# A change to a kernel

A Trainium2 kernel in raw Bass. Each change is traced through the code before it is run; then its result is given, and at the end why.

## The inputs

From the reference program:

~~~python
kernel_name = 'mk_xattn_ffn_d2_seqx_r4_3f2755'
~~~

The reference program's inputs, by name, type and shape:

~~~text
x: float32 [16, 128, 512]
ctx_2048: float32 [16, 128, 512]
L0_xattn_w_in: float32 [384, 128]
L0_xattn_b_in: float32 [384]
L0_xattn_w_out: float32 [128, 128]
L0_xattn_b_out: float32 [128]
L0_xattn_w_ct: float32 [128, 128]
L0_xattn_b_ct: float32 [128]
L0_ffn_weight1: bfloat16 [1408, 512]
L0_ffn_weight2: bfloat16 [1408, 512]
L0_ffn_weight3: bfloat16 [512, 1408]
L1_xattn_wq: float32 [512, 512]
L1_xattn_bq: float32 [512]
L1_xattn_wkv: float32 [1024, 512]
L1_xattn_bkv: float32 [1024]
L1_xattn_wp: float32 [512, 512]
L1_xattn_bp: float32 [512]
L1_ffn_gate_w: float32 [32, 512]
L1_ffn_bias: float32 [32]
L1_ffn_w_gate: float32 [32, 256, 512]
L1_ffn_w_up: float32 [32, 256, 512]
L1_ffn_w_down: float32 [32, 512, 256]
L1_ffn_sg: float32 [256, 512]
L1_ffn_su: float32 [256, 512]
L1_ffn_sd: float32 [512, 256]
~~~

## The kernel

This version passes the check below. Parts that the changes do not touch are left out, as marked.

~~~python
import math
from contextlib import ExitStack
import concourse.bass as bass
from concourse import mybir
ALU = mybir.AluOpType
ACT = mybir.ActivationFunctionType
AX = mybir.AxisListType
F32 = mybir.dt.float32
F16 = mybir.dt.float16
BF16 = mybir.dt.bfloat16
U32 = mybir.dt.uint32
P = 128
NB, S, D = 16, 128, 512
# ... lines 14 to 16 left out
BAND = 64
WIN = P + 2 * BAND
QT = D // P
# ... lines 20 to 49 left out
def phase_layer0_attention(nc, T, I):
# ... lines 51 to 58 left out
    ident, identb = T["ident"], T["identb"]
# ... lines 60 to 67 left out
    mask = sb("band_mask", [P, 2, WIN], BF16)
# ... lines 69 to 77 left out
    va = sb("v_ones", [P, 2, QT, H0, 2 * D0], F32)
    mx = sb("row_max", [P, 2, 4 * QT], F32)
    mparts = sb("max_parts", [16, 2, P], BF16)
    pt = sb("probs_t", [P, 8, 2 * WIN - BAND], F32)
    oc = sb("o_cols", [P, D], F32)
    rs = sb("o_recip", [P, 16], F32)
    on = sb("o_rows", [P, QT, H0 * D0], F32)
# ... lines 85 to 91 left out
    sca = sb("sc_blocks", [SBP, 3, 2, BLK], BF16)
    scf = sb("sc_work", [SBP, 3, 2, BLK], F32)
    sums = sb("sc_sums", [P, 3], F32)
    mean = sb("sc_mean", [P, 3], BF16)
    am = sb("sc_am", [SBP, 3, 2], F32)
    qf = sb("sc_qf", [SBP, 3, 2], BF16)
    rqf = sb("sc_rqf", [SBP, 3, 2], F32)
    scb = sb("sc_bf", [SBP, 3, 2, BLK], BF16)
    lvl = sb("nf4_scaled", [P, 2, CH], BF16)
    above = sb("nf4_above", [P, 2, NLV, CH], F16)
    ident16 = sb("ident_f16", [P, P], F16)
    half16 = sb("nf4_half_step", [P, NLV - NDV, P], F16)
    cut = sb("nf4_sign_at", [P, NLV - NDV], F32)
    nmr = sb("neg_mean_rstd", [P, NB, 1], F32)
    rsum = sb("row_sum", [P, NB, 1], F32)
    negmean = sb("neg_mean", [P, NB, 1], F32)
    sqsum = sb("square_sum", [P, NB, 1], F32)
    unread = sb("unread", [P, 2, D], BF16)
    fold = sb("nf4_fold", [P, MBLK // P // 2, BLK], BF16)
    masked = sb("masked_scores", [P, 2, 2, WIN], BF16)
    ones = T["ones"]
    M = [ctx.enter_context(nc.psum_tensor(f"ps_max{k}", [P, 2, WIN], F32)) for k in range(2)]
    SP = [ctx.enter_context(nc.psum_tensor(f"ps_sc{k}", [P, 2, WIN], F32)) for k in range(2)]
    O = ctx.enter_context(nc.psum_tensor("ps_o", [P, D], F32))
    NF = ctx.enter_context(nc.psum_tensor("ps_nf4", [P, CH], F32))
    G = [ctx.enter_context(nc.psum_tensor(f"ps_g{k}", [P, D], F32)) for k in range(2)]
    dr_parts = [nc.dram_tensor(f"dr_parts{k}", [2, 2, 3, P // 2, D], BF16).ap() for k in range(2)]
    dr_max = nc.dram_tensor("dr_max", [4, 2, 16, P], BF16).ap()
    dr_sc = nc.dram_tensor("dr_sc", [3, MBLK], BF16).ap()
    dr_rep = nc.dram_tensor("dr_rep", [3, MBLK], BF16).ap()
    s_w, s_wo, s_wn = dma_sem("a_weights"), dma_sem("a_weights_out"), [dma_sem(f"a_nf4_in{m}") for m in range(3)]
    s_x = [dma_sem(f"a_xin{k}") for k in range(len(X_AT) - 1)]
    s_scw, s_scr, s_repw, s_repr = (dma_sem(n) for n in ("a_sc_wr", "a_sc_rd", "a_rep_wr", "a_rep_rd"))
    s_pw = [[dma_sem(f"a_parts_wr{k}{g}") for g in range(2)] for k in range(2)]
    s_ld = [dma_sem("a_stack_g0"), dma_sem("a_stack_g1")]
    s_mw, s_mw0, s_mr0 = dma_sem("a_max_wr"), dma_sem("a_first_max_wr"), dma_sem("a_first_max_rd")
    s_mr = [dma_sem("a_max_rd0"), dma_sem("a_max_rd1")]
    s_ctx = [dma_sem("a_ctx0"), dma_sem("a_ctx1")]
    s_c, s_cx, s_ko, s_sc = sem("a_const"), sem("a_const_pool"), sem("a_k_ones"), sem("a_sc")
    s_st, s_mv, s_std, s_rstd = sem("a_bn"), sem("a_mv"), sem("a_std"), sem("a_rstd")
    s_sum, s_nf = sem("a_sc_sum"), sem("a_nf4")
    s_abs, s_fold, s_am = sem("a_nf4_magnitudes"), sem("a_nf4_fold"), sem("a_block_max")
    s_rs1, s_rs2 = sem("a_row_sum"), sem("a_square_sum")
    s_sg, s_cut, s_nmr = sem("a_nf4_sign"), sem("a_nf4_sign_at"), sem("a_neg_mean_rstd")
    s_i16, s_lv, s_ab, s_lm, s_nw = sem("a_ident_f16"), sem("a_nf4_scaled"), sem("a_nf4_above"), sem("a_nf4_mm"), sem("a_nf4_done")
    s_xn, s_proj, s_p1, s_res, s_p2, s_p3 = (sem(n) for n in
        ("a_xn", "a_proj", "a_part1", "a_resid", "a_part2", "a_part3"))
    s_vp, s_v = sem("a_v_proj"), sem("a_v")
    s_smax, s_mx, s_mT, s_mp = sem("a_smax"), sem("a_max"), sem("a_max_t"), sem("a_max_parts")
    s_s, s_e, s_pv = sem("a_scores"), sem("a_exp"), sem("a_pv")
# ... lines 142 to 147 stand in the diff
    def batches(e, body):
        for b in range(2):
            body(0, b, b, b == 0, False, False)
        with nc.Fori(1, NB // 2 - 1, engines=[e.engine], hint_back_edge=True) as j:
            for b in range(2):
                body(j, 2 * j + b, b, False, False, False)
        for b in range(2):
            body(NB // 2 - 1, NB - 2 + b, b, False, True, b == 1)
    def kept(kp):
        return (BAND, 2 * WIN) if kp == 0 else (0, 2 * WIN - BAND)
    def chunk_cols(qt):
        lo, hi = max(0, qt * P - BAND), min(D, qt * P + P + BAND)
        return lo, hi, lo - (qt * P - BAND)
    blocks = [(0, 8), (1, 8), (2, 22)]
    PRODUCTS = [(qst, 0, [(0, 0, 2), (2, 0, 3), (5, 0, 1)]), (kst, 1, [(0, 0, 3), (3, 0, 1), (4, 0, 2)])]
    NF_INC = 5
    MEAN_AT = D - 4
    NSG = NLV - NDV
    nb = CH // BLK
    blocked = lambda t: t.rearrange("p (n k) -> p n k", k=BLK)
    columns = lambda m: blocked(wn[:, bass.ds(m * CH, CH)])
    of_block = lambda t, m: t[:, bass.ds(m * nb, nb)].rearrange("p (n o) -> p n o", o=1).broadcast_to((P, nb, BLK))
    SIGN_AT = [[[8], [9, 10], [], [], [], [11], [12], [13, 14]], [[8], [9], [10], [], [11], [12], [13], [14]]]
    MCOL = MBLK * BLK // P
    MNB = MBLK // P
    PIECES = [(m, lo, lo + MNB // 2, fold[:]) for m in (1, 2) for lo in (0, MNB // 2)]
    def load_x(e, k):
        lo, hi = X_AT[k:k + 2]
        e.dma_start(x[:, lo:hi, :], I["x"][lo:hi].rearrange("b s d -> s b d")).then_inc(s_x[k], 16)
    with nc.Block() as block:
        @block.sync
        def _(sp):
            load_x(sp, 0)
            sp.dma_start(w_in[:], I["w_in_t"].rearrange("e (c o) -> e c o", c=3)).then_inc(s_w, 16)
            sp.dma_start(bias[:, 0:3], I["b_in"]).then_inc(s_w, 16)
            sp.dma_start(bv_row[:], row(I["b_in_row"][2 * P:3 * P])).then_inc(s_w, 16)
            load_x(sp, 1)
            sp.dma_start(bias[:, 3:4], I["b_out"]).then_inc(s_wo, 16)
            sp.dma_start(bias[:, 4:5], I["b_ct"]).then_inc(s_wo, 16)
            sp.dma_start(w_out[:], I["w_out_t"]).then_inc(s_wo, 16)
            sp.dma_start(w_ct[:], I["w_ct"]).then_inc(s_wo, 16)
            def write_parts(i, b):
                sp.wait_ge(s_p1, 2 * i + 2)
                sp.wait_ge(s_p2, 2 * i + 2)
                sp.wait_ge(s_p3, 2 * i + 2)
                for g in range(2):
                    sp.dma_start(dr_parts[b][g].rearrange("a c r t -> r (a c) t"), parts[64 * g:64 * g + 64].rearrange("p a c t -> p (a c) t")).then_inc(s_pw[b][g], 16)
            def load_stack(i, b, g, n):
                sp.wait_ge(s_pw[b][g], n)
                for stack, src, slots in PRODUCTS:
# ... lines 198 to 200 left out
            def max_out(b, g, u):
                sp.wait_ge(s_mp, 2 * u + 2)
                sp.dma_start(dr_max[2 * b + g].rearrange("c a t -> a c t"), mparts[:]).then_inc(s_mw, 16)
# ... lines 204 to 211 left out
            def body(j, i, b, first, last, final):
# ... lines 213 to 218 left out
                if not final:
# ... lines 220 to 223 left out
                if not final:
# ... lines 225 to 230 left out
        def _(pool):
            for m in (ident, identb):
# ... lines 233 to 235 left out
            for m in (ident, identb):
                pool.affine_select(out=m[:], in_=m[:], compare_op=ALU.not_equal, fill=1.0, base=0,
                                   pattern=[[-1, P]], channel_multiplier=1).then_inc(s_cx, 1)
            pool.affine_select(out=mask[:], in_=mask[:], compare_op=ALU.is_ge, fill=NEG, base=0,
                               pattern=[[0, 2], [1, WIN]], channel_multiplier=-1).then_inc(s_cx, 1)
            pool.wait_ge(s_cx, 6)
            pool.affine_select(out=mask[:], in_=mask[:], compare_op=ALU.is_ge, fill=NEG, base=2 * BAND,
                               pattern=[[0, 2], [-1, WIN]], channel_multiplier=1).then_inc(s_cx, 1)
# ... lines 244 to 270 left out
            pool.wait_ge(s_mp, 2)
            pool.dma_start(dr_max[0].rearrange("c a t -> a c t"), mparts[:]).then_inc(s_mw0, 16)
# ... lines 273 to 284 left out
        def _(act):
# ... lines 286 to 292 left out
            def first_part(i, b, k):
                act.wait_ge(s_proj, 2 * i + 1 + k)
                if k == 0 and (not isinstance(i, int) or i > 0):
                    for g in range(2):
                        act.wait_ge(s_pw[1 - b][g], (8 * (i - b) + 16) if b else 8 * i)
                act.activation(parts[:, k, 0, :], G[k][:], ACT.Identity, bias=bias[:, k:k + 1]).then_inc(s_p1, 1)
# ... lines 299 to 319 left out
            def ot_copy(i):
                act.wait_ge(s_ob, i + 1)
                ge(act, s_op, i)
                act.activation(ot[:], G[1][:], ACT.Copy).then_inc(s_otc, 1)
            def relu(i):
                act.wait_ge(s_op, i + 1)
                ge(act, s_y, i)
                act.activation(ro[:], G[0][:], ACT.Relu, bias=bias[:, 3:4]).then_inc(s_ro, 1)
# ... lines 328 to 364 left out
            def body(j, i, b, first, last, final):
                if isinstance(i, int) and i == 1:
# ... lines 367 to 371 left out
                    for k in SIGN_AT[0][c]:
                        nf4_sign(2 * i, 0, k)
                    if c == 2 and not first:
                        o_copy(2 * i - 1, 1)
                    if c in (2, 6) and first:
                        magnitudes(0 if c == 2 else 1)
                    if c in (2, 3) and not last:
                        first_part(i + 2, b, c - 2)
                    if c in (4, 5) and not last:
                        second_part(i + 2, c - 4)
                for c in range(8):
                    exps(2 * i + 1, c)
                    for k in SIGN_AT[1][c]:
                        nf4_sign(2 * i + 1, 1, k)
                    if c in (2, 6) and first:
                        magnitudes(2 if c == 2 else 3)
                    if c == 1 and not first:
                        ot_copy(i - 1)
                    if c == 3:
                        o_copy(2 * i, 0)
                    if c == 4 and not first:
                        relu(i - 1)
            batches(act, body)
            o_copy(2 * NB - 1, 1)
            for k in range(NDV, NLV - 2):
                nf4_sign(NCH - 1, 0, k)
            ot_copy(NB - 1)
            for k in range(NLV - 2, NLV):
                nf4_sign(NCH - 1, 0, k)
            relu(NB - 1)
        @block.tensor
        def _(pe):
            pe.wait_ge(s_w, 16 * 3)
            pe.wait_ge(s_cx, 7)
            pe.wait_ge(s_c, 3)
            def proj(i, b, k):
                if k == 0:
                    pe.wait_ge(s_xn, i + 1)
                pe.matmul(G[k][:], w_in[:, k, :], xn[:, b, :], start=True, stop=True).then_inc(s_proj, 1)
            def proj_v(i, b):
                for t in range(QT):
                    mm = pe.matmul(G[0][:, t * P:(t + 1) * P], xn[:, b, t * P:(t + 1) * P], w_in[:, 2, :], start=True, stop=True)
                mm.then_inc(s_vp, 1)
            def smax(u, b, g, c):
                hp, qt = c // QT, c % QT
                lo, hi, off = chunk_cols(qt)
                m = M[c % 2]
                ge(pe, s_mx, 8 * u + c - 1)
                for k in range(2):
                    h = 4 * g + 2 * hp + k
# ... lines 422 to 430 stand in the diff
                ge(pe, s_e, 8 * u + c - 1)
                s = SP[c % 2]
                a, z = kept(kp)
                pe.matmul(s[:].rearrange("p a w -> p (a w)")[:, a:z], identb[:],
                          mask[:].rearrange("p a w -> p (a w)")[:, a:z], start=True, stop=False)
                for k in range(2):
                    kt = 2 * kp + k
                    lo, hi, off = chunk_cols(kt)
                    mm = pe.matmul(s[:, k, off:off + hi - lo], kst[0:98, b, h, kt * P:(kt + 1) * P],
                                   qst[0:98, b, h, lo:hi], start=False, stop=(k == 1))
                mm.then_inc(s_s, 1)
            def pv(u, b, g, kp):
                pe.wait_ge(s_e, 8 * u + 4 * kp + 4)
                if kp == 0:
                    ge(pe, s_oc, u)
                for k in range(2):
                    kt = 2 * kp + k
                    lo, hi, off = chunk_cols(kt)
                    for j in range(4):
                        mm = pe.matmul(O[32 * j:32 * j + 32, lo:hi], va[:, b, kt, 4 * g + j, :],
                                       pt[:, 4 * kp + j, k * WIN + off - kept(kp)[0]:k * WIN + off - kept(kp)[0] + hi - lo],
                                       start=(kt == 0), stop=(kt == QT - 1), skip_group_check=True)
                mm.then_inc(s_pv, 1)
            def o_turn(u):
                pe.wait_ge(s_oc, u + 1)
                for t in range(QT):
                    mm = pe.transpose(G[0][:, t * P:(t + 1) * P], oc[:, t * P:(t + 1) * P], ident[:])
                mm.then_inc(s_oT, 1)
            def o_back(i):
                pe.wait_ge(s_on, 2 * i + 2)
                for t in range(QT):
                    mm = pe.transpose(G[1][:, t * P:(t + 1) * P], on[:, t, :], ident[:])
                mm.then_inc(s_ob, 1)
            def out_proj(i):
                pe.wait_ge(s_otc, i + 1)
                pe.wait_ge(s_on, 2 * i + 2)
                pe.matmul(G[0][:], w_out[:], ot[:], start=True, stop=True).then_inc(s_op, 1)
            def ct(i):
                pe.wait_ge(s_y, i + 1)
                pe.matmul(G[1][:], w_ct[:], yy[:], start=True, stop=True).then_inc(s_ct, 1)
            def nf4_sum(m, g, ks):
                pe.wait_ge(s_ab, NF_INC * m + NF_INC)
                if ks[0] == 0:
                    ge(pe, s_nw, m)
                if NDV in ks:
                    pe.wait_ge(s_sg, NSG * m + NSG)
                for k in ks:
                    mm = pe.matmul(NF[:], ident16[:] if k < NDV else half16[:, k - NDV, :], above[:, g, k, :], start=(k == 0), stop=(k == NLV - 1), skip_group_check=True)
                if ks[-1] == NLV - 1:
                    mm.then_inc(s_lm, 1)
            NF_KS = [0, 2, 4, 6] + list(range(8, NLV))
            NF_AT = [[], [0, 2], [4, 6], [8], [9, 10], [11], [12, 13], [14]]
            def nf4_mean(lo, hi):
                pe.wait_ge(s_sum, 2 * min(lo, 1) + 1)
                pe.matmul(G[0][:, MEAN_AT + lo:MEAN_AT + hi], ones[0:SBP, :], sums[0:SBP, lo:hi], start=True, stop=True).then_inc(s_sum, 1)
            for i in range(2):
                if i == 1:
                    pe.wait_ge(s_v, 1)
                    pe.wait_ge(s_p1, 2)
                    pe.wait_ge(s_res, 2)
                for k in range(2):
                    proj(i, i, k)
                if i == 0:
                    pe.wait_ge(s_p1, 1)
                    pe.wait_ge(s_res, 1)
                    proj_v(0, 0)
            for g in range(2):
                if g == 0:
                    pe.wait_ge(s_res, 4)
                    pe.wait_ge(s_p1, 4)
                pe.wait_ge(s_ld[g], 96)
# ... lines 502 to 508 stand in the diff
                for c in range(8):
# ... lines 510 to 516 stand in the diff
                            pe.wait_ge(s_mr0, 16)
# ... lines 518 to 527 stand in the diff
                        nf4_sum(2 * i - 1, 1, NF_AT[c])
                    if c == 1 and not last:
                        if not first:
                            pe.wait_ge(s_on, 2 * i - 1)
                        else:
# ... lines 533 to 539 stand in the diff
                            pe.wait_ge(s_p1, 2 * i + 5)
                            pe.wait_ge(s_res, 2 * i + 5)
                        else:
                            pe.wait_ge(s_on, 2 * i - 1)
                        proj_v(i + 1, 1 - b)
                    if c == 5:
                        pv(2 * i, b, 0, 0)
                    if c == 6 and not first:
                        if not final:
                            pe.wait_ge(s_v, i + 2)
                        else:
                            pe.wait_ge(s_on, 2 * i - 1)
                        o_turn(2 * i - 1)
                for c in range(8):
                    if c == 0:
# ... lines 555 to 560 stand in the diff
                    scores(2 * i + 1, b, 1, c)
                    if c == 1:
                        if not last:
# ... lines 564 to 586 stand in the diff
                    if c == 5:
                        pv(2 * i + 1, b, 1, 0)
                    if c == 6:
                        if first:
# ... lines 591 to 598 stand in the diff
                        ct(i - 1)
            pe.wait_ge(s_i16, 1 + NSG)
            pe.wait_ge(s_ko, 1)
            pe.wait_ge(s_wo, 16 * 4)
            batches(pe, body)
            i = NB - 1
            pv(2 * i + 1, 1, 1, 1)
            pe.wait_ge(s_on, 2 * i + 1)
            o_turn(2 * i + 1)
            nf4_sum(NCH - 2, 1, NF_KS)
            pe.wait_ge(s_x1, i)
            o_back(i)
            out_proj(i)
            nf4_sum(NCH - 1, 0, NF_KS)
            ct(i)
        @block.vector
        def _(dve):
            dve.memset(T["eps"][:], EPS).then_inc(s_c, 1)
            dve.memset(ones[:], 1.0).then_inc(s_c, 1)
            dve.memset(va[:], 1.0).then_inc(s_c, 1)
            def row_stats(lo, hi):
                for b in range(lo, hi):
                    dve.wait_ge(s_x[[k for k in range(len(X_AT) - 1) if X_AT[k] <= b][-1]], 16)
                    layer_norm_stats(dve, x, b, stats, mv, s_st, s_mv)
            def row_scale(k, lo, hi):
                dve.wait_ge(s_std, k + 2)
                dve.reciprocal(rstd[:, lo:hi], std[:, lo:hi]).then_inc(s_rstd, 1)
                dve.wait_ge(s_rstd, k + 1)
                mean = mv[:, lo:hi, 0:1] if k < 2 else negmean[:, lo:hi]
                dve.scalar_tensor_tensor(out=nmr[:, lo:hi], in0=mean, scalar=-1.0 if k < 2 else 1.0, in1=rstd[:, lo:hi],
                                         op0=ALU.mult, op1=ALU.mult).then_inc(s_nmr, 1)
            row_stats(0, 2)
            row_scale(0, 0, 2)
            def norm_x(i, b):
                ge(dve, s_proj, 2 * i - 2)
                ge(dve, s_vp, i - 1)
                dve.tensor_scalar(xn[:, b, :], x[:, i, :], mv[:, i, 0:1], rstd[:, i, :],
                                  ALU.subtract, ALU.mult).then_inc(s_xn, 1)
            def resid_part(i, k):
                dve.wait_ge(s_p1, 2 * i + k + 1)
                ge(dve, s_p3, 2 * i + k - 1)
                dve.scalar_tensor_tensor(out=resid[:, k, :], in0=G[k][:], scalar=bias[:, k:k + 1],
                                         in1=parts[:, k, 0, :], op0=ALU.add, op1=ALU.subtract).then_inc(s_res, 1)
            def third_part(i, k):
                dve.wait_ge(s_p2, 2 * i + k + 1)
                dve.tensor_tensor(parts[:, k, 2, :], resid[:, k, :], parts[:, k, 1, :], ALU.subtract).then_inc(s_p3, 1)
            def gated(i, b):
                dve.wait_ge(s_ro, i + 1)
                dve.wait_ge(s_ctx[b], 8 * (i - b) + 16)
                ge(dve, s_ct, i)
                dve.tensor_tensor(yy[:], ro[:], ctx_sb[:, b, :], ALU.mult).then_inc(s_y, 1)
            def v_copy(i, b):
                dve.wait_ge(s_vp, i + 1)
                ge(dve, s_pv, 4 * i - 4)
                dve.tensor_tensor(va[:, b, :, :, 0:D0], G[0][:].rearrange("p (t h d) -> p t h d", t=QT, d=D0),
                                  bv_row[:].rearrange("p (o h d) -> p o h d", o=1, d=D0).broadcast_to((P, QT, H0, D0)),
                                  ALU.add).then_inc(s_v, 1)
            def take_max(u, g, c):
                hp, qt = c // QT, c % QT
                lo, hi, off = chunk_cols(qt)
                dve.wait_ge(s_smax, 8 * u + c + 1)
                if c == 0:
                    ge(dve, s_mT, u - 1)
                ge(dve, s_mx, 8 * u + c - 1)
                dve.nop(nofuse=True)
                for k in range(2):
                    at = 8 * hp + QT * k + qt
# ... lines 666 to 681 stand in the diff
                o4 = G[0][:].rearrange("p (a w) -> p a w", w=2 * D0)
                dve.wait_ge(s_oT, u + 1)
                ge(dve, s_on, u)
                dve.reciprocal(rs[:].rearrange("p (a o) -> p a o", o=1), o4[:, :, D0:D0 + 1]).then_inc(s_rs, 1)
                dve.wait_ge(s_rs, u + 1)
                if g == 0:
                    ge(dve, s_ob, i)
                dve.tensor_tensor(on[:, :, 64 * g:64 * g + 64].rearrange("p t (h d) -> p t h d", d=D0),
                                  o4[:, :, 0:D0].rearrange("p (t h) d -> p t h d", t=QT),
                                  rs[:].rearrange("p (t h o) -> p t h o", t=QT, o=1).broadcast_to((P, QT, 4, D0)),
                                  ALU.mult).then_inc(s_on, 1)
            def add_x(i):
                dve.wait_ge(s_ct, i + 1)
                dve.scalar_tensor_tensor(out=x[:, i, :], in0=G[1][:], scalar=bias[:, 4:5], in1=x[:, i, :],
                                         op0=ALU.add, op1=ALU.add).then_inc(s_x1, 1)
            norm_x(0, 0)
            norm_x(1, 1)
            row_stats(2, 4)
            dve.wait_ge(s_cx, 7)
            dve.tensor_copy(ident16[:], ident[:]).then_inc(s_i16, 1)
            for k in range(NDV, NLV):
                dve.tensor_scalar(half16[:, k - NDV, :], ident[:], (LEVELS[k + 1] - LEVELS[k]) / 2, None, ALU.mult).then_inc(s_i16, 1)
                dve.memset(cut[:, k - NDV:k - NDV + 1], -between(STEPS[k])).then_inc(s_cut, 1)
            resid_part(0, 0)
            resid_part(0, 1)
            third_part(0, 0)
            third_part(0, 1)
            v_copy(0, 0)
            def block_max(j):
                m, lo, hi, buf = PIECES[j]
                dve.wait_ge(s_abs, j + 1)
                for t, k in enumerate((BLK // 2, BLK // 4, BLK // 8)):
                    dve.tensor_tensor(buf[:, :, 0:k], buf[:, :, 0:k], buf[:, :, k:2 * k], ALU.max).then_inc(s_fold, 1)
                    dve.wait_ge(s_fold, 3 * j + t + 1)
                dve.tensor_reduce(sc1[:, m * MNB + lo:m * MNB + hi], buf[:, :, 0:BLK // 8], AX.X, ALU.max).then_inc(s_am, 1)
            n = [0]
            def chain(op):
                n[0] += 1
                op.then_inc(s_nf, 1)
                dve.wait_ge(s_nf, n[0])
            def block_recip(lo, hi):
                at = slice(lo * MNB, hi * MNB)
                dve.wait_ge(s_am, 1 if lo == 0 else 5)
                chain(dve.tensor_scalar(rsc1[:, at], sc1[:, at], TINY, None, ALU.max))
                chain(dve.reciprocal(rsc1[:, at], rsc1[:, at]))
            def block_sums(lo, hi):
                dve.wait_ge(s_scr, 16 if lo == 0 else 32)
                dve.tensor_reduce(sums[0:SBP, lo:hi], sca[:, lo:hi].rearrange("p m s k -> p m (s k)"), AX.X, ALU.add).then_inc(s_sum, 1)
            def block_mean(lo, hi):
                dve.wait_ge(s_sum, 2 * min(lo, 1) + 2)
                chain(dve.tensor_scalar(mean[:, lo:hi], G[0][:, MEAN_AT + lo:MEAN_AT + hi], 1.0 / MBLK, None, ALU.mult))
            def block_scales(lo, hi):
                k = hi - lo
                a, f, c, q, rq, t = scb[:, lo:hi], scf[:, lo:hi], sca[:, lo:hi], qf[:, lo:hi], rqf[:, lo:hi], am[:, lo:hi]
                mean_of = mean[0:SBP, lo:hi].rearrange("p (m a b) -> p m a b", a=1, b=1).broadcast_to((SBP, k, 2, BLK))
                bc = lambda v: v.rearrange("p m (s o) -> p m s o", o=1).broadcast_to((SBP, k, 2, BLK))
                chain(dve.tensor_tensor(a, c, mean_of, ALU.subtract))
                chain(dve.tensor_reduce(t, a, AX.X, ALU.max, apply_absolute_value=True))
                chain(dve.reciprocal(t, t))
                chain(dve.tensor_scalar(q, t, 128.0, None, ALU.mult))
                chain(dve.reciprocal(rq, q))
                chain(dve.tensor_tensor(a, a, bc(q), ALU.mult))
                chain(dve.tensor_scalar(f, a, RND, None, ALU.add))
                chain(dve.tensor_scalar(f, f, -RND, 127.0, ALU.add, ALU.min))
                chain(dve.tensor_scalar(f, f, -128.0, None, ALU.max))
                chain(dve.tensor_tensor(a, f, bc(rq), ALU.mult))
                dve.tensor_tensor(a, a, mean_of, ALU.add).then_inc(s_sc, 1)
            dve.wait_ge(s_wn[0], 16)
            dve.tensor_reduce(sc1[:, 0:MNB], blocked(wn[:, 0:MCOL]), AX.X, ALU.max, apply_absolute_value=True).then_inc(s_am, 1)
            resid_part(1, 0)
            resid_part(1, 1)
            third_part(1, 0)
# ... lines 754 to 760 stand in the diff
            block_sums(0, 1)
            block_recip(0, 1)
            def nf4_scale(m, g):
                ge(dve, s_ab, NF_INC * (m - 1))
                ge(dve, s_sg, NSG * (m - 1))
                dve.scalar_tensor_tensor(out=blocked(lvl[:, g, :]), in0=columns(m), scalar=-TINY, in1=of_block(rsc1, m),
                                         op0=ALU.add, op1=ALU.mult).then_inc(s_lv, 1)
            def nf4_compare(m, g, c):
                if c == 0:
                    dve.wait_ge(s_lv, m + 1)
                    ge(dve, s_lm, m - 1)
                if c < 4:
                    for k in range(2 * c, 2 * c + 2):
                        op = dve.tensor_scalar(above[:, g, k, :], lvl[:, g, :], STEPS[k], LEVELS[k + 1] - LEVELS[k], ALU.is_gt, ALU.mult)
                    op.then_inc(s_ab, 1)
                if c == 4:
                    dve.wait_ge(s_ab, NF_INC * m + 4)
                    dve.tensor_tensor(above[:, g, 0:8:2, :], above[:, g, 0:8:2, :], above[:, g, 1:8:2, :], ALU.add).then_inc(s_ab, 1)
            def nf4_weight(m):
                dve.wait_ge(s_lm, m + 1)
                dve.wait_ge(s_repr, 16 if isinstance(m, int) and m < 2 else 48)
                dve.scalar_tensor_tensor(out=columns(m), in0=blocked(NF[:]), scalar=SIGN_BASE, in1=of_block(rep, m),
                                         op0=ALU.add, op1=ALU.mult).then_inc(s_nw, 1)
            nf4_scale(0, 0)
            block_mean(0, 1)
            def body(j, i, b, first, last, final):
                second = isinstance(i, int) and i == 1
# ... lines 788 to 795 stand in the diff
                        v_copy(i + 1, 1 - b)
                    if c in (3, 7) and first:
                        block_max(0 if c == 3 else 1)
                    if c == 5 and first:
                        block_scales(0, 1)
                    if c == 5 and second:
                        block_sums(1, 3)
                        block_recip(1, 3)
                    if c in (6, 7) and not last:
                        third_part(i + 2, c - 6)
                    if c == 7 and not first:
                        o_norm(i - 1, 1)
                    if c == 0:
                        if not first:
                            nf4_weight(2 * i - 2)
                    nf4_compare(2 * i, 0, c)
                    if c == 2:
                        nf4_scale(2 * i + 1, 1)
# ... lines 814 to 821 stand in the diff
                        block_scales(1, 3)
                    if c in (3, 7) and first:
                        block_max(2 if c == 3 else 3)
                    if c == 6 and not first:
                        gated(i - 1, 1 - b)
                    if c == 7:
                        o_norm(i, 0)
                    if c == 0:
                        if not first:
                            nf4_weight(2 * i - 1)
                    nf4_compare(2 * i + 1, 1, c)
                    if c == 2:
                        nf4_scale(2 * i + 2, 0)
                if first:
                    row_scale(2, DVE_ROWS, NB)
                if not first:
                    add_x(i - 1)
            batches(dve, body)
            nf4_weight(NCH - 3)
            o_norm(NB - 1, 1)
            for c in range(8):
                nf4_compare(NCH - 1, 0, c)
            nf4_weight(NCH - 2)
            def next_stats(lo, hi):
                for b in range(lo, hi):
                    dve.bn_stats(T["stats"][:, b, :], x[:, b, :]).then_inc(s_st, 1)
            next_stats(0, 2)
            gated(NB - 1, 1)
            next_stats(2, 4)
            nf4_weight(NCH - 1)
            add_x(NB - 1)
            dve.tensor_reduce(T["wmax"][:], rep[:, 0:2 * MBLK // P].rearrange("p (m k) -> p m k", m=2), AX.X, ALU.max,
                              apply_absolute_value=True).then_inc(s_nw, 1)
    ctx.close()
def layer_norm_stats(dve, x, b, stats, mv, s_st, s_mv):
    dve.bn_stats(stats[:, b, :], x[:, b, :]).then_inc(s_st, 1)
    dve.wait_ge(s_st, b + 1)
    dve.bn_aggr(mv[:, b, :], stats[:, b, :]).then_inc(s_mv, 1)
def attention_weights(nc, ctx, nat):
    sb = lambda n, s, d: ctx.enter_context(nc.sbuf_tensor(n, s, d))
    sem = lambda n: ctx.enter_context(nc.semaphore(n))
    return {
        "bank": ctx.enter_context(nc.psum_tensor("c_r0", [P, D], F32)),
        "nat": nat,
        "int": sb("c_wint", [P, 2, KT, D], BF16),
        "absmax": sb("c_wam", [P, 2, KT], F32),
        "scale": sb("c_wscale", [P, 2, KT], F32),
        "recip": sb("c_wrecip", [P, 2, KT], F32),
        "diag": sb("c_diag", [P, KT, P], F32),
        "kv": sb("c_wkv", [P, KT, 2 * D], F32),
# ... lines 872 to 901 left out
def round_attention_weights(dve, W, ident, part):
# ... lines 903 to 921 left out
    elif part == 7:
        for t in range(KT):
            op = dve.tensor_scalar(W["diag"][:, t, :], ident[:], W["scale"][:, 1, t:t + 1], None, ALU.mult)
# ... lines 925 to 927 left out
def phase_layer0_ffn(nc, T, I, W):
# ... lines 929 to 934 left out
    x, wn, ident, identb, ones = T["x"], T["wn"], T["ident"], T["identb"], T["ones"]
# ... lines 936 to 958 left out
    PS = [W["bank"] if k == 5 else T["gate_banks"][k - 6] if k > 5 else ctx.enter_context(nc.psum_tensor(f"f_ps{k}", [P, 512], F32)) for k in range(8)]
# ... lines 960 to 968 left out
    def ge(e, s, val):
        if not isinstance(val, int) or val > 0:
            e.wait_ge(s, val)
# ... lines 972 to 1006 left out
    with nc.Block() as block:
# ... lines 1008 to 1013 left out
        def _(pool):
            pool.tensor_copy(ident16[:], ident[:]).then_inc(s_i16, 1)
# ... lines 1016 to 1021 left out
        def _(pe):
# ... lines 1023 to 1029 left out
            pe.transpose(PS[7][0:2, 0:P], T["wmax"][:], ident[:]).then_inc(s_wmm, 1)
# ... lines 1031 to 1103 left out
        def _(act):
# ... lines 1105 to 1109 left out
            turned = 0
            for p, (what, n, _, _) in enumerate(order):
                if what != "x":
                    turned += 1
                if p == 0:
                    root(0)
                if what == "wa":
                    act.wait_ge(s_wT, turned)
# ... lines 1118 to 1145 left out
        def _(dve):
# ... lines 1147 to 1164 left out
            def split_rows(gi, t):
                i = GT * gi + t
                if not (isinstance(gi, int) and i < 2):
# ... lines 1168 to 1179 left out
            dve.tensor_scalar(wmd[:], ident[0:2, 0:2], wm[:, 0:1], None, ALU.mult).then_inc(s_wm, 1)
# ... lines 1181 to 1194 left out
            turned = 0
            for p, (what, n, _, _) in enumerate(order):
                if what != "x":
                    turned += 1
                if what == "wd":
                    dve.wait_ge(s_wT, turned)
# ... lines 1201 to 1212 left out
            def body(g, last):
                for ft in range(FT):
                    tile(g * FT + ft, ft, ft % 2)
                    if last:
# ... lines 1217 to 1224 left out
                        if 1 <= ft <= WEIGHT_PARTS:
                            round_attention_weights(dve, W, ident, ft - 1)
# ... lines 1227 to 1246 left out
def phase_layer1_attention(nc, T, I, W):
    ctx = ExitStack()
    sb = lambda n, s, d: ctx.enter_context(nc.sbuf_tensor(n, s, d))
    sem = lambda n: ctx.enter_context(nc.semaphore(n))
    x, ident, identb, ones = T["x"], T["ident"], T["identb"], T["ones"]
# ... lines 1252 to 1296 left out
    R = [W["bank"]] + [ctx.enter_context(nc.psum_tensor(f"c_r{k}", [P, D], F32)) for k in range(1, 3)]
# ... lines 1298 to 1301 left out
    s_q, s_qs, s_qb, s_kc, s_v, s_vc = (sem(n) for n in
        ("c_q_mm", "c_q_scale", "c_q_bias", "c_k_copy", "c_v_mm", "c_v_copy"))
    s_S, s_nm, s_ex, s_T, s_pc, s_pv = (sem(n) for n in ("c_scores", "c_max", "c_exp", "c_p_turn", "c_p_copy", "c_pv"))
    s_oc, s_on, s_rs, s_om, s_och, s_oq = (sem(n) for n in ("c_o_copy", "c_o_turn", "c_o_rs", "c_o_norm", "c_o_step", "c_oq_done"))
# ... lines 1306 to 1309 left out
    def ge(e, s, val):
        if not isinstance(val, int) or val > 0:
            e.wait_ge(s, val)
# ... lines 1313 to 1327 left out
    with nc.Block() as block:
        @block.sync
        def _(sp):
            def load(g, par):
                ge(sp, s_k, 4 * g - 4)
                ge(sp, s_v, 2 * g - 2)
# ... lines 1334 to 1367 left out
        def _(pe):
# ... lines 1369 to 1388 left out
            def v_proj(g, par, bb, half):
# ... lines 1390 to 1397 left out
                if half == 1:
                    mm.then_inc(s_v, 1)
# ... lines 1400 to 1448 left out
            def turn(n, k):
                pe.wait_ge(s_ex, n + 1)
                ge(pe, s_pc, n - 1)
                for j in range(4):
                    mm = pe.transpose(TB[k % 2][:, j * P:(j + 1) * P], pr[:, k % 2, j, :], ident[:])
# ... lines 1454 to 1459 left out
            def o_turn(i):
                pe.wait_ge(s_oc, i + 1)
                ge(pe, s_os, i)
                for t in range(KT):
                    mm = pe.transpose(R[2][:, t * P:(t + 1) * P], oc[:, t * P:(t + 1) * P], ident[:])
                mm.then_inc(s_on, 1)
# ... lines 1466 to 1479 left out
            def next_turn(m):
# ... lines 1481 to 1485 left out
                for t in range(KT):
                    mm = pe.transpose(R[m % 2][:, t * P:(t + 1) * P], next_rows(m, m + 1)[:, t * P:(t + 1) * P], ident[:])
# ... lines 1488 to 1555 left out
        def _(act):
# ... lines 1557 to 1591 left out
            def piece(g, par, k):
# ... lines 1593 to 1598 left out
                elif k == 4:
                    xq_copy(g, 1)
                    sx_copy(g)
                    if isinstance(g, int) and g == 0:
# ... lines 1603 to 1607 left out
            def o_copy(i):
                act.wait_ge(s_pv, 4 * i + 4)
                ge(act, s_on, i)
# ... lines 1611 to 1627 left out
            def body(g, par, first, last):
                for bb in range(GB):
                    i = 2 * g + bb
                    start = first and bb == 0
                    for ot in range(KT):
# ... lines 1633 to 1651 left out
                        if isinstance(g, int) and g == NG - 2 and bb == 1 and ot == 3:
# ... lines 1653 to 1662 left out
        def _(dve):
            QS = 5
            def row_scale(g, bb):
# ... lines 1666 to 1676 left out
                dve.tensor_scalar(sxd[:, bb, :], ident[:], am[:, 1:2], None, ALU.mult)
# ... lines 1678 to 1684 left out
            def v_copy(g, par, bb):
                dve.wait_ge(s_v, 2 * g + bb + 1)
# ... lines 1687 to 1720 left out
            def o_norm(i, bb):
                c0 = OS * i
                dve.wait_ge(s_on, i + 1)
# ... lines 1724 to 1773 left out
            def body(g, par, first, last):
                for bb in range(GB):
                    i = 2 * g + bb
                    start = first and bb == 0
                    for ot in range(KT):
# ... lines 1779 to 1794 left out
                        if isinstance(g, int) and g == NG - 2 and bb == 1 and ot == 2:
# ... lines 1796 to 1816 left out
def phase_layer1_moe(nc, T, I, out):
    ctx = ExitStack()
    sb = lambda n, s, d: ctx.enter_context(nc.sbuf_tensor(n, s, d))
    sem = lambda n: ctx.enter_context(nc.semaphore(n))
    x, ident, ones = T["x"], T["ident"], T["ones"]
# ... lines 1822 to 1844 left out
    def ge(e, s, val):
        if not isinstance(val, int) or val > 0:
            e.wait_ge(s, val)
# ... lines 1848 to 1924 left out
    def old(e):
        return not isinstance(e, int) or e >= 2
    with nc.Block() as block:
        @block.gpsimd
        def _(pool):
# ... lines 1930 to 1949 left out
            def gather(e, buf, q):
                here = isinstance(e, int) and e < 4
# ... lines 1952 to 2032 left out
        def _(pe):
# ... lines 2034 to 2043 left out
            def lists_turn(q):
                pe.wait_ge(s_lc, q + 1)
                ge(pe, s_lr, q)
                pe.transpose(LTB[:, 0, :], lsb[:, 0:S0], ident[:])
                for k in range(2):
                    mm = pe.matmul(LTB[S1 * k:S1 * k + S1, 1, :], lsb[:, S0:CAP], ident[:], start=True, stop=True, skip_group_check=True)
# ... lines 2050 to 2057 left out
            def last_turn(b):
                pe.wait_ge(s_h, b - HL + 1)
                ge(pe, s_tc, b - HL - 1)
                for t in range(KT):
                    mm = pe.transpose(YB[b % 2][:, t * P:(t + 1) * P], h[:, b, t * P:(t + 1) * P], ident[:])
# ... lines 2063 to 2070 left out
            def logits_turn():
                pe.wait_ge(s_lgc, 1)
                for c in range(4):
                    mm = pe.transpose(LT[:, c * P:(c + 1) * P], lgt[:, c * P:(c + 1) * P], ident[:])
# ... lines 2075 to 2098 left out
            def turn(e, par, buf, q):
# ... lines 2100 to 2102 left out
                if isinstance(e, int) and e == 0:
# ... lines 2104 to 2107 left out
                for t in range(KT):
                    mm = pe.transpose(XB[t // 2][:, t % 2, 0:S0], xg[:, buf, t * P:(t + 1) * P], ident[:])
                    if buf % 2 == 0:
                        mm = pe.transpose(XB[t // 2][:, t % 2, S0:2 * P], xgp[:, buf // 2, t * P:(t + 1) * P], ident[:])
# ... lines 2112 to 2130 left out
            def down(e, par):
                pe.wait_ge(s_wd[par], 8 * (e - par) + 16)
                pe.wait_ge(s_it, e + 1)
                for a in range(2):
                    if isinstance(e, int) and e == 0:
# ... lines 2136 to 2263 left out
        def _(dve):
# ... lines 2265 to 2285 left out
            def onehots(q, half, tiles):
                if tiles[0] == 0 and not (isinstance(q, int) and q == 0):
# ... lines 2288 to 2423 left out
def build(nc, I, out):
    with ExitStack() as ctx:
        sb = lambda n, s, d: ctx.enter_context(nc.sbuf_tensor(n, s, d))
        T = {
            "ctx": ctx,
            "x": sb("x_sb", [P, NB, D], F32),
            "ident": sb("ident", [P, P], F32),
# ... lines 2431 to 2438 left out
        with nc.sbuf_tensor("nf4_w", [P, WCOL], BF16) as wn, ExitStack() as kept, ExitStack() as ahead:
# ... lines 2440 to 2496 left out
    I = {k[3:]: nc.dram_tensor(k, v.shape, mybir.dt.from_np(v.dtype), kind="ExternalInput").ap() for k, v in arrays.items()}
# ... lines 2498 to 2501 left out
~~~

## The check

Each version is built for the chip and then run in the instruction-level simulator with its race detector on. The run must end, and the outputs must be finite and agree with the reference within bounds. A version can fail by a data race, a semaphore race, a deadlock, NaN or inf, wrong values, a read of memory that it has not written, or a refusal by the build. The simulator fills memory that was never written with NaN and refuses most reads of bytes that still belong to an earlier tile. The race detector takes semaphore waits and drains, with what follows from them, as order. Queue order serves between TensorE's matmuls and transposes, except in the row-tile case below; on another engine it does not order a compute instruction's write after an earlier compute instruction's read, whatever the distance. It also counts as data races, when nothing orders them, two engines on one PSUM bank and 32-partition quadrant, reads included; two matmuls from different row tiles of one tiling mode into one bank and quadrant; and two Pool instructions in which different Q7 cores both read or both write the same 16 partitions, the cores being counted from each operand's start partition. A wait on an engine's compute instruction covers its earlier compute instructions. Most reads of SBUF or PSUM bytes last written under another tensor's name are refused, padding included.

## Change 1, to the kernel above

~~~diff
--- before.py
+++ after.py
@@ -142,6 +142,7 @@
     s_oc, s_oT, s_rs, s_on = sem("a_o_copy"), sem("a_o_turn"), sem("a_o_recip"), sem("a_o_norm")
     s_ob, s_otc, s_op, s_ro = sem("a_o_back"), sem("a_ot_copy"), sem("a_out"), sem("a_relu")
     s_y, s_ct, s_x1 = sem("a_gated"), sem("a_ct"), sem("a_x1")
+    FIRST_MT, MT, MT_AT = G[0][0:16, 0:P], M[1][0:16, :, WIN - BAND:WIN], QT - 1
     def ge(e, s, v):
         if not isinstance(v, int) or v > 0:
             e.wait_ge(s, v)
@@ -422,9 +423,9 @@
                     mm = pe.matmul(m[:, k, off:off + hi - lo], qst[0:96, b, h, qt * P:qt * P + P],
                                    kst[0:96, b, h, lo:hi], start=True, stop=True)
                 mm.then_inc(s_smax, 1)
-            def max_t(u, g):
+            def max_t(u, g, out):
                 pe.wait_ge(s_mx, 8 * u + 8)
-                pe.transpose(G[g][0:16, 0:P], mx[:, g, :], ident[:]).then_inc(s_mT, 1)
+                pe.transpose(out, mx[:, g, :], ident[:]).then_inc(s_mT, 1)
             def scores(u, b, g, c):
                 kp, j = c // 4, c % 4
                 h = 4 * g + j
@@ -502,7 +503,7 @@
                 for c in range(8):
                     smax(g, 0, g, c)
                 if g == 0:
-                    max_t(0, 0)
+                    max_t(0, 0, FIRST_MT)
             pe.wait_ge(s_mp, 2)
             nf4_mean(0, 1)
             def body(j, i, b, first, last, final):
@@ -510,7 +511,13 @@
                     if c == 0:
                         if not final:
                             pe.wait_ge(s_ld[0], 96 * (i + 2))
+                    if c == MT_AT:
+                        if not final:
+                            pe.wait_ge(s_mx, 8 * (2 * i + 2) + c - 1)
+                        max_t(2 * i + 1, 1, MT)
                     if not final:
+                        if c == MT_AT + 2:
+                            pe.wait_ge(s_mp, 4 * i + 4)
                         smax(2 * i + 2, 1 - b, 0, c)
                     if c == 0:
                         if first:
@@ -518,10 +525,6 @@
                         else:
                             pe.wait_ge(s_mr[0], 16 * i)
                     scores(2 * i, b, 0, c)
-                    if c == 0:
-                        pe.wait_ge(s_mp, 4 * i + 2)
-                        ge(pe, s_x1, i - 1)
-                        max_t(2 * i + 1, 1)
                     if c == 1 and not first:
                         pv(2 * i - 1, 1 - b, 1, 1)
                     if c and not first:
@@ -533,7 +536,7 @@
                             pe.wait_ge(s_nf, 3)
                         proj(i + 2, b, 0)
                     if c == 2 and not last:
-                        pe.wait_ge(s_mp, 4 * i + 4)
+                        ge(pe, s_x1, i - 1)
                         proj(i + 2, b, 1)
                     if c == 4 and not final:
                         if not last:
@@ -555,6 +558,11 @@
                         if not final:
                             pe.wait_ge(s_ld[1], 96 * (i + 2))
                     if not final:
+                        if c == MT_AT:
+                            pe.wait_ge(s_mx, 8 * (2 * i + 3) + c - 1)
+                            max_t(2 * i + 2, 0, MT)
+                        if c == MT_AT + 2:
+                            pe.wait_ge(s_mp, 4 * i + 6)
                         smax(2 * i + 3, 1 - b, 1, c)
                     if c == 0:
                         pe.wait_ge(s_mr[1], 16 * i + 16)
@@ -564,23 +572,16 @@
                             pe.wait_ge(s_p1, 2 * i + 6)
                             pe.wait_ge(s_res, 2 * i + 6)
                         else:
-                            pe.wait_ge(s_mp, 4 * i + 4)
-                        if not final:
-                            if first:
-                                pe.wait_ge(s_v, 2)
-                            else:
-                                pe.wait_ge(s_on, 2 * i)
-                            if isinstance(i, int) and i == 1:
-                                nf4_mean(1, 3)
-                            max_t(2 * i + 2, 0)
+                            pe.wait_ge(s_x1, i - 1)
+                        if isinstance(i, int) and i == 1:
+                            pe.wait_ge(s_on, 2 * i)
+                            nf4_mean(1, 3)
                         pv(2 * i, b, 0, 1)
                         if not first:
                             o_back(i - 1)
                     if c:
                         nf4_sum(2 * i, 0, NF_AT[c])
                     if c == 3 and not first:
-                        if not final:
-                            pe.wait_ge(s_mp, 4 * i + 6)
                         if isinstance(i, int) and i == 1:
                             pe.wait_ge(s_nf, 16)
                         out_proj(i - 1)
@@ -591,8 +592,6 @@
                             pe.wait_ge(s_v, 2)
                         else:
                             pe.wait_ge(s_ro, i)
-                        if first:
-                            pe.wait_ge(s_mp, 4 * i + 6)
                         o_turn(2 * i)
                     if c == 7 and not first:
                         pe.wait_ge(s_otc, i)
@@ -666,16 +665,16 @@
                     op = dve.tensor_tensor_reduce(masked[:, c % 2, k, off:off + hi - lo], M[c % 2][:, k, off:off + hi - lo], mask[:, k, off:off + hi - lo],
                                                   1.0, -3e38, ALU.add, ALU.max, mx[:, g, at:at + 1])
                 op.then_inc(s_mx, 1)
-            def max_parts(u, g):
-                mt = G[g][0:16, 0:P]
+            def max_parts(u, mt):
+                turned = lambda t: t.rearrange("p (a w) -> p a w", w=BAND)
                 dve.wait_ge(s_mT, u + 1)
                 if isinstance(u, int) and u == 1:
                     dve.wait_ge(s_mw0, 16)
                 else:
                     ge(dve, s_mw, 16 * (u - 1))
-                dve.tensor_scalar(mparts[:, 0, :], mt, -1.0, None, ALU.mult).then_inc(s_mp, 1)
+                dve.tensor_scalar(turned(mparts[:, 0, :]), mt, -1.0, None, ALU.mult).then_inc(s_mp, 1)
                 dve.wait_ge(s_mp, 2 * u + 1)
-                dve.scalar_tensor_tensor(out=mparts[:, 1, :], in0=mt, scalar=-1.0, in1=mparts[:, 0, :],
+                dve.scalar_tensor_tensor(out=turned(mparts[:, 1, :]), in0=mt, scalar=-1.0, in1=turned(mparts[:, 0, :]),
                                          op0=ALU.mult, op1=ALU.subtract).then_inc(s_mp, 1)
             def o_norm(i, g):
                 u = 2 * i + g
@@ -754,7 +753,7 @@
             third_part(1, 1)
             for c in range(8):
                 take_max(0, 0, c)
-            max_parts(0, 0)
+            max_parts(0, FIRST_MT.rearrange("p (a w) -> p a w", w=BAND))
             for c in range(8):
                 take_max(1, 1, c)
             row_scale(1, 2, DVE_ROWS)
@@ -788,8 +787,8 @@
                 for c in range(8):
                     if not final:
                         take_max(2 * i + 2, 0, c)
-                    if c == 1:
-                        max_parts(2 * i + 1, 1)
+                    if c == MT_AT:
+                        max_parts(2 * i + 1, MT)
                     if c in (3, 4) and not last:
                         resid_part(i + 2, c - 3)
                     if c == 5 and not final:
@@ -814,8 +813,8 @@
                 for c in range(8):
                     if not final:
                         take_max(2 * i + 3, 1, c)
-                    if c == 2 and not final:
-                        max_parts(2 * i + 2, 0)
+                        if c == MT_AT:
+                            max_parts(2 * i + 2, MT)
                     if c == 2 and second:
                         block_mean(1, 3)
                     if c == 3 and second:
~~~

### Trace

1. The diff, in order.
- New names `FIRST_MT` (G[0], 16 partitions, 128 columns), `MT` (M[1], 16 partitions, both halves, columns 192:256, since WIN = 256) and `MT_AT` = 3.
- `max_t` takes its output as an argument. The prologue's call uses FIRST_MT.
- PE, first half: `max_t(2i+1)` moves from c = 0 (G[1]) to c = 3 (MT), and a wait on s_mp 4i+4 comes before smax c = 5. The waits on s_mp 4i+2 and s_x1 at c = 0 go.
- PE, c = 2: s_mp 4i+4 becomes `ge(pe, s_x1, i - 1)` before `proj(i + 2, b, 1)`.
- PE, second half: `max_t(2i+2)` moves from c = 1 (G[0]) to c = 3 (MT), and s_mp 4i+6 is waited at c = 5. At c = 1 the last-case wait becomes s_x1 i-1; the s_v 2 / s_on 2i waits remain only as s_on at i = 1. The s_mp waits before out_proj and o_turn go.
- DVE: `max_parts` takes a three-dimensional view, writes mparts through `turned`, and runs at c = 3 in both halves.

2. Do the MT columns hold live scores? `chunk_cols`: qt = 0 gives lo 0, hi 192, off 64, so columns 64:256. qt = 1 and qt = 2 give 0:256. qt = 3 gives lo 320, hi 512, off 0, so 0:192. M[1] takes odd c, thus qt 1 and 3. At c = 3 and c = 7 columns 192:256 are neither written by smax nor read by take_max. Both 64-column pieces are in one 2 KiB bank.

3. Transpose against the c = 1 read, first half i = 0: PE waits s_mx 8·2+2 = 18, meaning take_max(2, c = 0 and 1) has completed. The c = 1 read of M[1] is over. `max_t(1)` itself needs s_mx 16, already met. At a middle i = 5: 8·12+2 = 98 against 96. Final i = 15: no smax; max_t(31) waits 256, the end of take_max(31, 7), the last reader of M[1].

4. smax c = 3 then writes M[1] with start=True while MT holds the result. Does this destroy it? The Trainium skill's PSUM page says such a matmul clears has_written bits over the bank, not data, and unwritten bytes stay readable. Nothing accumulates onto MT. Both writes are TensorE instructions in order, both starting at partition 0.

5. Could DVE read MT while PE writes that bank? DVE at c = 3 runs `take_max(2i+2, 0, 3)` first, whose `dve.wait_ge(s_smax, 8 * u + c + 1)` requires smax c = 3 complete; max_parts comes after it in the program. The next M[1] write is smax c = 5, behind `pe.wait_ge(s_mp, 4 * i + 4)`; max_parts(2i+1) raises s_mp to 2(2i+1)+2 = 4i+4. Smax c = 4 uses M[0]. The second half has u = 2i+2 and 4i+6, the same match. The PSUM bank rule is kept on both sides.

6. Is mx overwritten before its transpose? take_max(2i+3, c = 0) waits s_mT 2i+2, which includes max_t(2i+1), issued at c = 3 of the first half. take_max(2i+2, c = 0) waits 2i+1, which includes max_t(2i) from the previous body. For i = 0 that is the prologue's transpose, s_mT 1.

7. Cycle test. PE at c = 3 needs take_max c = 0, 1 and, for earlier scores, exps c = 0. DVE reaches take_max c = 3, which needs smax c = 3, issued after max_t with no need of max_parts. DVE then needs s_mT, already issued. PE waits on max_parts' s_mp only at c = 5. In the second half PE's c = 0 wait on s_mr[1] needs max_parts(2i+1), done in the first half. Scores(2i+2) uses s_mr[0] in the next body, after max_parts(2i+2). SP's body is left out; both max_parts calls stay in the same order relative to resid_part and third_part, and move only later. No cycle shows.

8. G[1] after the removals. proj(i+2, 1) at c = 2 overwrites what add_x(i-2) read: `ge(pe, s_x1, i - 1)` covers add_x 0..i-2. For i = 0 the prologue waits s_res 4 and s_p1 4. For i = 1 body 0 waited s_p1 6 and s_res 6. o_back(i-1) at second-half c = 1 follows s_p1/s_res 2i+6, or for the last bodies s_x1 i-1: 13 at i = 14, 14 at i = 15, which add_x(12) and add_x(13) have supplied at the ends of bodies 13 and 14.

9. G[0] after the removals. proj(i+2, 0) waits s_on 2i-1 (o_norm(i-1, 0)); for i = 0 it waits s_nf 3, and block_mean(0,1) is the third chained step, after max_parts(0). nf4_mean(1,3) at i = 1 keeps s_on 2, which is o_norm(0,1) after o_turn(1). out_proj(i-1) itself waits `s_on, 2 * i + 2` with i-1, thus 2i; at i = 1 it also waits s_nf 16: 3 + 10 + 2 + 1 = 16. o_turn(2i) waits s_ro i, or in body 0 s_v 2, the read of proj_v(1). No G[0] reader lacks a wait.

10. Did the removed s_v 2 guard va? pv(2, kp = 0) in body 1 reads va of batch 1. The s_v 2 wait before o_turn(0) at c = 6 of body 0 remains. Later bodies use s_v i+2 from the previous body. pv(0) has s_v 1 from the prologue.

11. mparts: the waits s_mw0 and s_mw 16(u-1) are unchanged, so the DMA read of unit u-1 ends before the write. The later max_parts makes anything SP infers from s_mp stronger.

12. Operands. max_parts: input [16, 2, 64] PSUM fp32, output [16, 2, 64] bf16 SBUF; the second op has one PSUM tensor and one SBUF tensor. FIRST_MT gets the same view. Element order: column a·64+w goes to MT[a, w] and back to mparts a·64+w. max_t: 128 fp32 elements into a [16, 2, 64] pattern, one bank, runs contiguous. The Trainium skill's pairwise-word caveat is for 1- and 2-byte transposes, not fp32. Whether the builder's transpose accepts a three-dimensional output for a flat [128, 128] identity is not printed; the element count agrees.

13. Weighing: no race, cycle or lost value was found. The riskiest new access is DVE's read of MT in the bank that smax writes; take_max's s_smax wait closes it before, and `pe.wait_ge(s_mp, 4 * i + 4)` closes it after. What is left is a shape check on the transpose and the unseen SP lines. The forecast is that the version passes.

Verdict before the run: it passes the check (chance of passing: 84 in 100).

### Result

The version passed the check. It also gave the right result on a Trainium2 chip.

## Why change 1 passed

A near version failed with a data race:

~~~text
PsumBankConflict: PSUM bank conflict (core 0): DVE READ(ps_max1) and the earlier PE WRITE(ps_max1) both use PSUM bank 1, partitions 0-31, and nothing orders them: the earlier instruction is PE instruction #62 and engine DVE is only synchronized with PE instructions through #60.
Prior Instruction I-1278 :  PE Matmult out=[dt.float32@ps_max1_set+256:[[512, 128], [1, 192]]] in=[dt.bfloat16@k_stack_set+4928:[[8192, 96], [1, 192]], dt.bfloat16@q_stack_set+4992:[[8192, 96], [1, 128]]] start_tensor_calc=True stop_tensor_calc=True tile_size=(128, 128) tile_position=(0, 0)  update:S[a_smax]++1
[cut]
~~~

From that version to this one:

~~~diff
--- before.py
+++ after.py
@@ -786,8 +786,8 @@
                 second = isinstance(i, int) and i == 1
                 for c in range(8):
+                    if not final:
+                        take_max(2 * i + 2, 0, c)
                     if c == MT_AT:
                         max_parts(2 * i + 1, MT)
-                    if not final:
-                        take_max(2 * i + 2, 0, c)
                     if c in (3, 4) and not last:
                         resid_part(i + 2, c - 3)
@@ -813,7 +813,7 @@
                 for c in range(8):
                     if not final:
+                        take_max(2 * i + 3, 1, c)
                         if c == MT_AT:
                             max_parts(2 * i + 2, MT)
-                        take_max(2 * i + 3, 1, c)
                     if c == 2 and second:
                         block_mean(1, 3)
~~~

It could most easily break where DVE reads `MT` in bank M[1] while PE still writes scores there. PE issues `max_t`, then `smax` c = 3 into the same bank and partitions. `s_mT` proves only the transpose done. The pass rests on program order in DVE: `take_max(2 * i + 2, 0, c)` stands before `max_parts`, and its `dve.wait_ge(s_smax, 8 * u + c + 1)` asks for 20 at u = 2, c = 3, which both smax matmuls must precede. Afterwards `pe.wait_ge(s_mp, 4 * i + 4)` holds smax c = 5 until the reads end; c = 4 uses M[0].

The near version put `max_parts` first. Its message fits exactly: DVE was synchronized through PE #60 (likely the transpose), while #62 writes ps_max1 at offset 256, width 192. That is k = 1, qt = 3; the k_stack offset 4928 = 4096 + 512 + 320 gives b = 1, h = 1, hence `smax(2, 1, 0, 3)`. The columns are disjoint from `MT`, but the bank is shared. The rule is in the PSUM skill page and the message: two engines on one bank and quadrant must be ordered, reads included. The second half has the same order fault; it was not run alone.

The trace in hindsight. Step 5 decided it: it placed `take_max` c = 3 before `max_parts` and found both the s_smax wait before the reads and the s_mp wait after them. Step 13 named the same access as the riskiest. The recounts hold: 18, 98 against 96, 256, 4i+4, 4i+6 and s_nf 16. Steps 7 and 11 leaned on SP lines partly left out; the pass settles that no deadlock or mparts race came of them. It also settles step 12's doubt: the builder took the [16, 2, 64] transpose output.

To carry over. When a result is moved into unused columns of a PSUM bank that another engine keeps writing, check that the reader waits for every later write issued to that bank and quadrant, beyond the one that made the result, and that the next write waits for the read.
